# First layer norm of an eight-batch adaLN transformer block: GpSimd start-up and the two-slot `n1` rotation

A Trainium2 kernel in raw Bass, reviewed for correctness before it was run.

## The reference

~~~python
import numpy as np
import jax
import jax.numpy as jnp
def _softmax(x, axis=-1):
    return jax.nn.softmax(x, axis=axis)
def _gelu(x):
    return jax.nn.gelu(x, approximate=True)
def _silu(x):
    return jax.nn.silu(x)
def _sigmoid(x):
    return jax.nn.sigmoid(x)
def _layernorm(x, axis=-1, eps=1e-05):
    m = jnp.mean(x, axis=axis, keepdims=True)
    v = jnp.var(x, axis=axis, keepdims=True)
    return (x - m) / jnp.sqrt(v + eps)
def _scatter_add(tgt, idx, src, axis=0):
    return tgt.at[idx].add(src)
def _segment_sum(src, seg, n):
    return jax.ops.segment_sum(src, seg, n)
kernel_name = 'mk_adaln_d1_jaxref_r8_e8f9ed'
def setup_inputs(seed: int=0):
    np.random.seed(seed)
    _w = jnp.asarray
    def _L0_attn_setup():
        import jax, jax.numpy as jnp
        import numpy as np
        import math
        B, S, DIM, HEADS = (2, 256, 128, 16)
        def _alibi_slopes(n_heads):
            def pow2_slopes(n):
                start = 2 ** (-2 ** (-(math.log2(n) - 3)))
                return [start * start ** i for i in range(n)]
            if math.log2(n_heads).is_integer():
                slopes = pow2_slopes(n_heads)
            else:
                closest = 2 ** math.floor(math.log2(n_heads))
                slopes = pow2_slopes(closest)
                slopes += pow2_slopes(2 * closest)[0::2][:n_heads - closest]
            return np.asarray(slopes, dtype=np.float32).reshape(n_heads, 1, 1)
        key = jax.random.key(seed)
        k1, k2, k3 = jax.random.split(key, 3)
        x = jax.random.normal(k1, (B, S, DIM), dtype=jnp.float32)
        W_qkv = jax.random.normal(k2, (3 * DIM, DIM), dtype=jnp.float32) * 0.02
        W_o = jax.random.normal(k3, (DIM, DIM), dtype=jnp.float32) * 0.02
        return {'x': x, 'W_qkv': W_qkv, 'W_o': W_o}
    _L0_attn_in = _L0_attn_setup()
    def _L0_ffn_setup():
        import jax, jax.numpy as jnp
        import numpy as np
        NUM_EXPERTS = 8
        HIDDEN = 128
        D_FF = 512
        SCALE = 0.8
        SPARSITY = 0.1
        def _perturb_attractive(w, scale=SCALE, sparsity=SPARSITY):
            a = jnp.abs(w)
            flat = a.ravel()
            n = flat.shape[0]
            k = max(1, int(n * sparsity / 2))
            s = jnp.sort(flat)
            thr_bot = s[k - 1]
            thr_top = s[n - k]
            tier = jnp.where(a >= thr_top, -1.0, jnp.where(a <= thr_bot, 1.0, 0.0))
            return w + scale * w * tier
        def _stack_expert_params(w):
            pw = _perturb_attractive(w)
            return jnp.concatenate([w[None], jnp.broadcast_to(pw, (NUM_EXPERTS - 1,) + w.shape)], axis=0)
        key = jax.random.key(seed)
        ks = jax.random.split(key, 6)
        B, S, H, F, E = (2, 256, HIDDEN, D_FF, NUM_EXPERTS)
        return {'x': jax.random.normal(ks[0], (B, S, H), dtype=jnp.float32), 'W1': jax.random.normal(ks[1], (H, F), dtype=jnp.float32) * (1.0 / np.sqrt(H)), 'b1': jax.random.normal(ks[2], (F,), dtype=jnp.float32) * 0.02, 'W2': jax.random.normal(ks[3], (F, H), dtype=jnp.float32) * (1.0 / np.sqrt(F)), 'b2': jax.random.normal(ks[4], (H,), dtype=jnp.float32) * 0.02, 'ln_gamma': jnp.ones((H,), dtype=jnp.float32), 'ln_beta': jnp.zeros((H,), dtype=jnp.float32), 'Wr': jax.random.normal(ks[5], (H, E), dtype=jnp.float32) * (1.0 / np.sqrt(H)), 'br': jnp.zeros((E,), dtype=jnp.float32)}
    _L0_ffn_in = _L0_ffn_setup()
    _L0_c = _w((lambda *s: np.random.randn(*s).astype(np.float32) * 0.05)(8, 128))
    _L0_wmod = _w((lambda *s: np.random.randn(*s).astype(np.float32) * 0.05)(128, 6 * 128) * 128 ** (-0.5))
    _d = {'L0_attn_x': _L0_attn_in['x'], 'L0_attn_W_qkv': _L0_attn_in['W_qkv'], 'L0_attn_W_o': _L0_attn_in['W_o'], 'L0_ffn_W1': _L0_ffn_in['W1'], 'L0_ffn_b1': _L0_ffn_in['b1'], 'L0_ffn_W2': _L0_ffn_in['W2'], 'L0_ffn_b2': _L0_ffn_in['b2'], 'L0_ffn_ln_gamma': _L0_ffn_in['ln_gamma'], 'L0_ffn_ln_beta': _L0_ffn_in['ln_beta'], 'L0_ffn_Wr': _L0_ffn_in['Wr'], 'L0_ffn_br': _L0_ffn_in['br'], 'L0_c': _L0_c, 'L0_wmod': _L0_wmod}
    _x0 = _d['L0_attn_x']
    _d['L0_attn_x'] = jax.random.normal(jax.random.fold_in(jax.random.key(seed), 1), (8, 256, 128), dtype=_x0.dtype)
    del _x0
    return _d
def reference(L0_attn_x, L0_attn_W_qkv, L0_attn_W_o, L0_ffn_W1, L0_ffn_b1, L0_ffn_W2, L0_ffn_b2, L0_ffn_ln_gamma, L0_ffn_ln_beta, L0_ffn_Wr, L0_ffn_br, L0_c, L0_wmod):
    def _L0_attn_ref(x, W_qkv, W_o):
        import jax, jax.numpy as jnp
        import numpy as np
        import math
        B, S, DIM, HEADS = (2, 256, 128, 16)
        def _alibi_slopes(n_heads):
            def pow2_slopes(n):
                start = 2 ** (-2 ** (-(math.log2(n) - 3)))
                return [start * start ** i for i in range(n)]
            if math.log2(n_heads).is_integer():
                slopes = pow2_slopes(n_heads)
            else:
                closest = 2 ** math.floor(math.log2(n_heads))
                slopes = pow2_slopes(closest)
                slopes += pow2_slopes(2 * closest)[0::2][:n_heads - closest]
            return np.asarray(slopes, dtype=np.float32).reshape(n_heads, 1, 1)
        b, s, d = x.shape
        h = HEADS
        hd = d // h
        scale = hd ** (-0.5)
        qkv = x @ W_qkv.T
        q, k, v = jnp.split(qkv, 3, axis=-1)
        q = q.reshape(b, s, h, hd).transpose(0, 2, 1, 3)
        k = k.reshape(b, s, h, hd).transpose(0, 2, 1, 3)
        v = v.reshape(b, s, h, hd).transpose(0, 2, 1, 3)
        scores = jnp.einsum('bhqd,bhkd->bhqk', q, k) * scale
        pos = jnp.arange(s)
        rel = (pos[None, :] - pos[:, None]).astype(scores.dtype)
        slopes = jnp.asarray(_alibi_slopes(h))
        scores = scores - slopes * rel
        causal_mask = pos[None, :] > pos[:, None]
        scores = jnp.where(causal_mask, jnp.finfo(scores.dtype).min, scores)
        weights = jax.nn.softmax(scores, axis=-1)
        out = jnp.einsum('bhqk,bhkd->bhqd', weights, v)
        out = out.transpose(0, 2, 1, 3).reshape(b, s, d)
        return out @ W_o.T
    def _L0_ffn_ref(x, W1, b1, W2, b2, ln_gamma, ln_beta, Wr, br):
        import jax, jax.numpy as jnp
        import numpy as np
        NUM_EXPERTS = 8
        HIDDEN = 128
        D_FF = 512
        SCALE = 0.8
        SPARSITY = 0.1
        def _perturb_attractive(w, scale=SCALE, sparsity=SPARSITY):
            a = jnp.abs(w)
            flat = a.ravel()
            n = flat.shape[0]
            k = max(1, int(n * sparsity / 2))
            s = jnp.sort(flat)
            thr_bot = s[k - 1]
            thr_top = s[n - k]
            tier = jnp.where(a >= thr_top, -1.0, jnp.where(a <= thr_bot, 1.0, 0.0))
            return w + scale * w * tier
        def _stack_expert_params(w):
            pw = _perturb_attractive(w)
            return jnp.concatenate([w[None], jnp.broadcast_to(pw, (NUM_EXPERTS - 1,) + w.shape)], axis=0)
        mu = jnp.mean(x, axis=-1, keepdims=True)
        var = jnp.mean(jnp.square(x - mu), axis=-1, keepdims=True)
        h = (x - mu) * jax.lax.rsqrt(var + 1e-05) * ln_gamma + ln_beta
        logits = jnp.einsum('bsh,he->bse', h, Wr) + br
        probs = jax.nn.softmax(logits, axis=-1)
        W1s = _stack_expert_params(W1)
        b1s = _stack_expert_params(b1)
        W2s = _stack_expert_params(W2)
        b2s = _stack_expert_params(b2)
        pre = jnp.einsum('bsh,ehf->besf', x, W1s) + b1s[None, :, None, :]
        act = jax.nn.gelu(pre)
        y = jnp.einsum('besf,efh->besh', act, W2s) + b2s[None, :, None, :]
        out = jnp.einsum('bse,besh->bsh', probs, y)
        return out
    x = L0_attn_x
    mod = (_silu(L0_c) @ L0_wmod).reshape(L0_c.shape[0], 6, 1, -1)
    sa, ca, ga, sb, cb, gb = (mod[:, 0], mod[:, 1], mod[:, 2], mod[:, 3], mod[:, 4], mod[:, 5])
    ga = (2 * (ga >= 0) - 1) * jnp.maximum(jnp.abs(ga), 0.25)
    gb = (2 * (gb >= 0) - 1) * jnp.maximum(jnp.abs(gb), 0.25)
    h = _layernorm(x, axis=-1) * (1 + ca) + sa
    x = x + ga * _L0_attn_ref(h, L0_attn_W_qkv, L0_attn_W_o)
    h = _layernorm(x, axis=-1) * (1 + cb) + sb
    x = x + gb * _L0_ffn_ref(h, L0_ffn_W1, L0_ffn_b1, L0_ffn_W2, L0_ffn_b2, L0_ffn_ln_gamma, L0_ffn_ln_beta, L0_ffn_Wr, L0_ffn_br)
    return x
_drawn_inputs = setup_inputs
def setup_inputs(seed=0):
    import zlib
    import numpy as np
    out = dict(_drawn_inputs(seed))
    spreads = {'L0_ffn_ln_gamma': (1.0, 0.6), 'L0_ffn_ln_beta': (0.0, 2.0), 'L0_ffn_br': (0.0, 2.0)}
    factors = {'L0_attn_W_qkv': 8.0,
     'L0_attn_W_o': 8.0,
     'L0_ffn_b1': 26.916,
     'L0_ffn_b2': 8.0,
     'L0_ffn_Wr': 3.939}
    for name, (base, spread) in spreads.items():
        noise = np.random.default_rng([zlib.crc32(name.encode()), seed]).standard_normal(out[name].shape)
        drawn = base * np.exp(spread * noise) if base else spread * noise
        out[name] = jnp.asarray(drawn.astype(out[name].dtype))
    for name, factor in factors.items():
        out[name] = (out[name] * factor).astype(out[name].dtype)
    return out
~~~

## The kernel before

This version produced NaN or inf:

~~~text
NonfiniteError: bank6 has 32768 nan elements, 100%
~~~

Parts that the change does not touch are left out, as marked.

~~~python
from contextlib import ExitStack
import math
import numpy as np
import concourse.bass as bass
from concourse import mybir
F32 = mybir.dt.float32
BF16 = mybir.dt.bfloat16
U32 = mybir.dt.uint32
ALU = mybir.AluOpType
ACT = mybir.ActivationFunctionType
AX = mybir.AxisListType
P = 128
B, S, D = 8, 256, 128
NH, HD = 16, 8
NBLK = S // P
FF = 512
NC = FF // P
NE = 8
G = 4
HG = NH // G
NPART = 3
R_PROD = NPART * NPART * HD
R_BIAS = 6
R_MAX = 2
R_S = R_PROD + R_BIAS
R_E = R_S + R_MAX
E_LAG = 6
T_FIRST = -9
AT_N1, AT_T, AT_QK, AT_SPLIT, AT_V = -9, -7, -6, -5, -4
AT_NMT = G
OWN_SPLIT = 2
AT_OT, AT_Y = E_LAG + G + 1, E_LAG + G + 2
NBITS = 31
NEG = -1.0e30
EPS = 1e-5
ROTS = 4
K_STAT = int(P * FF * 0.1 / 2)
K_B1 = int(FF * 0.1 / 2)
K_B2 = int(D * 0.1 / 2)
ROWS_STEP, VEC_STEP, WO_STEP = -7, -3, 5
ROW_DMAS = 4
T_END = AT_Y + G * (B - 1) + 1
LN1_AT = {-9: 1, -4: 2, 0: 3, 1: 4, 2: 5, 3: 6, 4: 7}
LN_STAT_AT = {30: 0, 33: 1, 36: 2}
LN_USE_AT = {32: 0, 34: 1, 37: 2}
LN_NEXT_AT = {33: 0, 35: 1, 38: 2}
W1_STEP, W2_STEP = 31, 35
B1_STEP, B1_USE = 0, 36
FFN_STEP = E_LAG + B * G
FIRST_STEP = B * G + 1
NF = 4
assert T_END - FFN_STEP - 1 == NC // 2 and NBITS <= W1_STEP and AT_Y + G * 5 < B1_USE
NPAIR = B // 2
POOL_SETS = 14
def adaln_block(nc, x, w_qkv, w_o, w1, b1, w2, b2, gamma, beta, wr, br, c, wmod,
                k_const, q_const, ident_c, probe_c, parts_dram, rows_dram, out):
    with ExitStack() as ctx:
        def sb(name, shape, dt=F32):
            return ctx.enter_context(nc.sbuf_tensor(name, shape, dt))
        def sem(name):
            return ctx.enter_context(nc.semaphore(name))
# ... lines 62 to 107 left out
        PT = sb("PT", [P, 2, 3, HG * P])
        U = sb("U", [P, 2, S])
        rden = sb("rden", [P, NBLK, HG])
        A = sb("A", [P, 2, NBLK, D])
        AT = sb("AT", [P, S])
        msk = sb("msk", [P, 3, FF], BF16)
        acc = sb("acc", [P, 4])
        ktab = sb("ktab", [P, 4])
        cond = sb("cond", [P, 4], U32)
        cur = sb("cur", [P, 4], U32)
        cand = sb("cand", [P, 4], U32)
        nxt = sb("nxt", [P, 4], U32)
        probe = sb("probe", [P, NBITS + 1, 4], U32)
        nm1 = sb("nm1", [P, B * NBLK])
        n2 = sb("n2", [P, 4, D])
        h2 = sb("h2", [P, NPAIR, 4, D])
        h2T = sb("h2T", [P, 2, 4 * P])
        mv3 = sb("mv3", [P, B * NBLK, 2])
        ve3 = sb("ve3", [P, B * NBLK])
        rs3 = sb("rs3", [P, B * NBLK])
        lgT = sb("lgT", [NE, 4 * P])
        lg = sb("lg", [P, 4, NE])
        lt = sb("lt", [P, 4, NE])
        ex = sb("ex", [P, 4, NE])
        eul = sb("eul", [P, 4, NE])
        lmax = sb("lmax", [P, 4])
        esum = sb("esum", [P, 4])
        esum1 = sb("esum1", [P, 4])
        pr = sb("pr", [P, 2, 2, 4])
        hid = sb("hid", [P, 2, NC, 4 * P])
        yt = sb("yt", [P, 2, 4, D])
        ob = sb("ob", [P, 2, 4, D])
        b2a = sb("b2a", [P, D])
        b2t = sb("b2t", [P, D])
        b2m = sb("b2m", [P, 2, P], BF16)
        rmask = hid.rearrange("p a c t -> p (a c t)").bitcast(BF16).rearrange("p (m k c t) -> p m k c t", m=2, k=2, c=NC)[:, 1]
        rtmp = sb("rtmp", [P, NC])
        yt_flat = yt.rearrange("p a i d -> p (a i d)")
        wqkv_in = yt_flat[:, 0:3 * D].rearrange("p (j d) -> p j d", j=3)
        wo_in = yt_flat[:, 3 * D:4 * D]
        wmod_sb = ob.rearrange("p a i d -> p (a i d)")[:, 0:6 * D]
        rows = lgT.rearrange("e (r d) -> e r d", r=4)
        rowt = n2[0:B, 0:2, :]
        beta_w = n2[:, 2, :]
        b1a = b1_bc
        banks = [ctx.enter_context(nc.psum_tensor(f"bank{i}", [P, 512], F32)) for i in range(8)]
        psS, psE, psO, psU, psQ, psX = banks[0:2], banks[2:4], banks[4], banks[5], banks[6], banks[7]
        x_in = [sem(f"x_in{b}") for b in range(B)]
        names = ["qkvw_in", "c_in", "ident_in", "wmod_in", "vec_in", "w1_in", "w2_in", "const_in", "bc_in", "probe_in", "mask_set",
                 "pool_set", "dve_set", "act_set", "pe_set",
                 "ln_stat", "ln_rstd", "neg_mean", "n1_done", "t_done", "h1_done", "qk_done", "v_done", "v_out",
                 "hi_done", "res_done", "mid_done", "split_done", "s_done", "max_done", "nmT_done", "nmhi_done",
                 "nmlo_done", "e_done", "exp_done", "sel_done", "pv_done", "u_done", "ut_done",
                 "rd_done", "a_done", "at_done", "at_out", "y_done", "x2_done", "rows_out",
                 "wog_done", "cand_done", "m_dve", "m_act",
                 "tot_done", "cond_done", "nxt_done", "ln2_stat", "ln2_rstd", "h2_done", "ln3_stat", "ln3_rstd",
                 "h2T_psum", "h2T_done", "lgT_done", "lgT_out", "lg_psum", "lg_read", "logit_done", "ex_done",
                 "f1_done", "f2_done", "gelu_done", "y_read", "ob_done", "pert_done", "b1p_done",
                 "b1abs_done", "b1m_done", "b1rank", "b2m_done", "b2rank", "b2p_done", "dve_self", "pool_self", "act_self"]
        q = {n: sem(n) for n in names}
        part_w = [sem(f"part_w{i}") for i in range(2)]
        stack_in = [sem(f"stack_in{i}") for i in range(ROTS)]
        rows_in = [sem(f"rows_in{i}") for i in range(ROW_DMAS)]
        stored = [sem(f"stored{i}") for i in range(2)]
        mrow_in = [sem(f"mrow_in{i}") for i in range(2)]
        psF = (psS[0], psS[1], psQ, psE[0])
        assert len(psF) == NF
        block = ctx.enter_context(nc.Block())
        ROT = lambda b: b % ROTS
        def batch_at(t, offset):
            k = t - offset
            return k // G if k % G == 0 and 0 <= k // G < B else None
        def lagged(t, lag):
            k = t - lag
            return (k // G, k % G, k) if 0 <= k < B * G else (None, None, None)
        def sel_bit(t):
            return t if 0 <= t < NBITS else None
        SETS = {}
        count = 0
        for name, k in (("sil1", 1), ("sil2", 1), ("silu", 1), ("wq", 1), ("wk", 1), ("wv", 1), ("wo", 1), ("sa", 1),
                        ("modT", 1), ("absg", 1), ("maxg", 1), ("sgn", 1), ("sgn2", 1), ("gates", 1), ("cb", 1),
                        ("rows", 1), ("cols", 1), ("wrg", 1), ("beta", 1), ("gs", 1), ("all", 1)):
            count += k
            SETS[name] = count
        @block.sync
        def _(sp):
            sp.dma_start(c_in[:, :], c).then_inc(q["c_in"], 16)
            sp.dma_start(x_all[:, 0], x[0].rearrange("(i p) d -> p i d", p=P)).then_inc(x_in[0], 16)
            sp.dma_start(wmod_sb[:, :], wmod).then_inc(q["wmod_in"], 16)
            sp.dma_start(x_all[:, 1], x[1].rearrange("(i p) d -> p i d", p=P)).then_inc(x_in[1], 16)
            sp.dma_start(w1_sb[:, :], w1).then_inc(q["w1_in"], 16)
            sp.dma_start(w2_sb[:, :, :], w2.rearrange("(c p) d -> p c d", p=P)).then_inc(q["w2_in"], 16)
            sp.dma_start(x_all[:, 2], x[2].rearrange("(i p) d -> p i d", p=P)).then_inc(x_in[2], 16)
            sp.dma_start(b1_bc[:, :], b1.partition_broadcast(P)).then_inc(q["bc_in"], 16)
            sp.dma_start(b2_bc[:, :], b2.partition_broadcast(P)).then_inc(q["bc_in"], 16)
            sp.dma_start(vecs[0:NC, :], b1.rearrange("(c p) -> c p", p=P)).then_inc(q["vec_in"], 16)
            for r, vec in enumerate((b2, gamma, beta)):
                sp.dma_start(vecs[NC + r:NC + r + 1, :], vec.rearrange("(a n) -> a n", a=1)).then_inc(q["vec_in"], 16)
            sp.dma_start(probe.rearrange("p n c -> p (n c)"), probe_c.partition_broadcast(P)).then_inc(q["probe_in"], 16)
            sp.dma_start(wr_sb[:, :], wr).then_inc(q["vec_in"], 16)
            sp.dma_start(br_bc[:, :], br.partition_broadcast(P)).then_inc(q["vec_in"], 16)
            def rot(a):
                return a.rearrange("r (h t) -> r h t", h=NH).unsqueeze(1).broadcast_to([a.shape[0], ROTS, NH, S])
            sp.dma_start(Qs[R_PROD:R_S], rot(q_const)).then_inc(q["const_in"], 16)
            sp.dma_start(Ks[R_PROD:R_E], rot(k_const)).then_inc(q["const_in"], 16)
            def load_rows():
                sp.wait_ge(q["dve_set"], SETS["rows"])
                sp.dma_start(rows_dram, rows[:, :, :]).then_inc(q["rows_out"], 16)
                sp.wait_ge(q["rows_out"], 16)
                for i in range(ROW_DMAS):
                    bs = slice(i * B // ROW_DMAS, (i + 1) * B // ROW_DMAS)
                    sp.dma_start(rows_bc[:, bs].rearrange("p b r d -> p (b r d)"),
                                 rows_dram[bs].rearrange("b r d -> (b r d)").partition_broadcast(P)).then_inc(rows_in[i], 16)
            def stack(b):
                i = b % 2
                sp.wait_ge(q["split_done"], b + 1)
                sp.dma_start(parts_dram[b, 0:6].rearrange("s p t -> p s t"), part8[:, i]).then_inc(part_w[i], 16)
                sp.dma_start(parts_dram[b, 6:8].rearrange("s p t -> p s t"), part8[:, i, 3:5]).then_inc(part_w[i], 16)
                if b >= ROTS:
                    sp.wait_ge(q["e_done"], 3 * G * (b - ROTS + 1))
                sp.wait_ge(part_w[i], 32 * (b // 2 + 1))
                for stack_t, first, turn in ((Qs, 0, 0), (Ks, NPART, P * S)):
                    part = parts_dram[b, first:first + NPART].rearrange("s (d h) t -> (s d) (h t)", d=HD)
                    three = bass.AP(tensor=part.tensor, offset=part.offset,
                                    ap=[list(part.ap[0]), [turn, NPART], [1, NH * S]])
                    sp.dma_start(stack_t[0:R_PROD, ROT(b)].rearrange("r h t -> r (h t)"), three).then_inc(stack_in[ROT(b)], 16)
            def mrows(b):
                sp.wait_ge(q["nmlo_done"], b + 1)
                sp.dma_start(Qs[R_S:R_S + 1, ROT(b)], nmT[:, b % 2, 0, :]).then_inc(mrow_in[b % 2], 16)
                sp.dma_start(Qs[R_S + 1:R_E, ROT(b)], nmT[:, b % 2, 1, :]).then_inc(mrow_in[b % 2], 16)
            for t in range(T_FIRST, T_END):
                b = batch_at(t, AT_NMT)
                if b is not None:
                    mrows(b)
                b = batch_at(t, AT_SPLIT)
                if b is not None:
                    stack(b)
                    if b == 1:
                        load_rows()
            for p in range(NPAIR - 1):
                sp.wait_ge(q["ob_done"], p + 1)
                sp.dma_start(out[2 * p:2 * p + 2].rearrange("b (i t) d -> t (b i) d", t=P), ob[:, p % 2]).then_inc(stored[p % 2], 16)
            for k in range(2):
                sp.wait_ge(q["ob_done"], NPAIR + k)
                sp.dma_start(out[B - 2 + k].rearrange("(i t) d -> t i d", t=P),
                             ob[:, (NPAIR - 1) % 2, NBLK * k:NBLK * (k + 1)]).then_inc(stored[(NPAIR - 1) % 2], 16)
            sp.wait_ge(stored[0], 16 * 2)
            sp.wait_ge(stored[1], 16 * 3)
        @block.gpsimd
        def _(gp):
            gp.memset(ones_b[:, :], 1.0).then_inc(q["pool_set"], 1)
            gp.memset(ones_f[:, :], 1.0).then_inc(q["pool_set"], 1)
            gp.memset(mask5[:, 0:HG, :], 0.0).then_inc(q["pool_set"], 1)
            gp.memset(mhalf[:, :], -0.5).then_inc(q["pool_set"], 1)
            for i in range(4):
                gp.memset(Vx[:, i], 1.0).then_inc(q["pool_set"], 1)
            gp.memset(beta_w[:, :], 1.0).then_inc(q["pool_set"], 1)
            for col, k in enumerate((K_STAT - 1, P * FF - K_STAT,
                                     2 * (P * FF - K_STAT) - P * FF, 2 * (K_STAT - 1) - P * FF)):
                gp.memset(ktab[:, col:col + 1], float(k)).then_inc(q["pool_set"], 1)
            def rstd(n0, n1_, k):
                gp.wait_ge(q["ln_stat"], k)
                gp.tensor_scalar(ve1[:, n0:n1_], mv1[:, n0:n1_, 1], EPS, None, op0=ALU.add).then_inc(q["pool_self"], 1)
                gp.tensor_scalar(nm1[:, n0:n1_], mv1[:, n0:n1_, 0], -1.0, None, op0=ALU.mult).then_inc(q["neg_mean"], 1)
                gp.wait_ge(q["pool_self"], k)
                gp.tensor_tensor(rs1[:, n0:n1_], ve1[:, n0:n1_], mhalf[:, n0:n1_], op=ALU.pow).then_inc(q["ln_rstd"], 1)
            def normal(b):
                gp.wait_ge(q["neg_mean"], b + 1)
                gp.wait_ge(q["ln_rstd"], b + 1)
                if b >= 2:
                    gp.wait_ge(q["t_done"], b - 1)
                for i in range(NBLK):
                    k = 2 * b + i
                    last = gp.tensor_scalar(n1[:, b % 2, i, :], x_all[:, b, i, :], nm1[:, k:k + 1], rs1[:, k:k + 1],
                                            op0=ALU.add, op1=ALU.mult)
                last.then_inc(q["n1_done"], 1)
            def lower_parts(b):
                i = b % 2
                gp.wait_ge(q["res_done"], b + 1)
                if b >= 2:
                    gp.wait_ge(part_w[i], 32 * (b // 2))
                gp.tensor_copy(part8[:, i, 1:5:3, :], resid[:, :, :]).then_inc(q["mid_done"], 1)
                gp.wait_ge(q["mid_done"], b + 1)
                gp.tensor_tensor(part8[:, i, 2:6:3, :], resid[:, :, :], part8[:, i, 1:5:3, :], op=ALU.subtract).then_inc(q["split_done"], 1)
            def gate(b):
                if b == 0:
                    gp.wait_ge(q["pe_set"], 6)
                gp.wait_ge(rows_in[b * ROW_DMAS // B], 16)
                gp.tensor_tensor(woTg[:, b, :], woT[:, :], rows_bc[:, b, 0, :], op=ALU.mult).then_inc(q["wog_done"], 1)
            own = [B]
            def deviation(ready, p, ve, mv, rs, done):
                ks = slice(4 * p, 4 * p + 4)
                own[0] += 1
                gp.wait_ge(q[ready], p + 1)
                gp.tensor_scalar(ve[:, ks], mv[:, ks, 1], EPS, None, op0=ALU.add).then_inc(q["pool_self"], 1)
                gp.wait_ge(q["pool_self"], own[0])
                gp.tensor_tensor(rs[:, ks], ve[:, ks], mhalf[:, ks], op=ALU.pow).then_inc(q[done], 1)
            def second_ln(p):
                deviation("ln2_stat", p, ve1, mv1, rs1, "ln2_rstd")
            def router_ln(p):
                deviation("ln3_stat", p, ve3, mv3, rs3, "ln3_rstd")
            def c_exp(p):
                gp.wait_ge(q["logit_done"], p + 1)
                gp.tensor_tensor(ex[:, :, :], eul[:, :, :], lg[:, :, :], op=ALU.pow).then_inc(q["ex_done"], 1)
            gp.memset(eul[:, :, :], math.e).then_inc(q["pool_set"], 1)
            gp.wait_ge(q["pool_set"], POOL_SETS)
            rstd(0, NBLK, 1)
            gp.wait_ge(q["ident_in"], 16)
            gp.tensor_copy(mask5[:, HG, :], ident[:, :]).then_inc(q["mask_set"], 1)
            gp.affine_select(out=mask5[:, 0:HG, :], in_=mask5[:, 0:HG, :], compare_op=ALU.is_ge, fill=NEG, base=0,
                             pattern=[[0, HG], [-1, P]], channel_multiplier=1).then_inc(q["mask_set"], 1)
            def bias_masks(i):
                gp.wait_ge(q["b1abs_done"], 1)
                for k in (2 * i, 2 * i + 1):
                    gp.tensor_scalar(rmask[:, k % 2, k // 2], b1a[:, :], colsa[:, k // 2:k // 2 + 1], None,
                                     op0=(ALU.is_gt, ALU.is_lt)[k % 2]).then_inc(q["b1m_done"], 1)
            for t in range(T_FIRST, T_END):
                b, g, e = lagged(t, E_LAG)
                if b is not None:
                    for j in range(3):
                        gp.wait_ge(q["exp_done"], 3 * e + j + 1)
                        if j == 0:
                            v = PT[:, e % 2, 0].rearrange("p (h q) -> p h q", h=HG)
                        else:
                            v = PT[:, e % 2, j].rearrange("p (h q) -> p h q", h=2)[:, :, 0:P]
                        gp.affine_select(out=v, in_=v, compare_op=ALU.is_ge, fill=0.0, base=0,
                                         pattern=[[0, v.shape[1]], [1, P]], channel_multiplier=-1).then_inc(q["sel_done"], 1)
                b = batch_at(t, AT_N1)
                if b:
                    normal(b)
                b = batch_at(t, AT_SPLIT)
                if b is not None and b >= OWN_SPLIT:
                    lower_parts(b)
                if t in LN1_AT:
                    b = LN1_AT[t]
                    rstd(NBLK * b, NBLK * (b + 1), b + 1)
                if 0 <= t - WO_STEP < B:
                    gate(t - WO_STEP)
                if 0 <= t - B1_STEP < NC:
                    bias_masks(t - B1_STEP)
                if t in LN_STAT_AT:
                    second_ln(LN_STAT_AT[t])
                if t - 1 in LN_NEXT_AT:
                    router_ln(LN_NEXT_AT[t - 1])
                if t == FFN_STEP:
                    c_exp(0)
            second_ln(NPAIR - 1)
            router_ln(NPAIR - 1)
            for p in range(1, NPAIR):
                c_exp(p)
        @block.scalar
        def _(act):
            act.dma_start(ident[:, :], ident_c).then_inc(q["ident_in"], 16)
            act.dma_start(wqkv_in[:, :, :], w_qkv.rearrange("(j p) d -> p j d", p=P)).then_inc(q["qkvw_in"], 16)
            act.dma_start(wo_in[:, :], w_o).then_inc(q["qkvw_in"], 16)
            act.wait_ge(q["pe_set"], 1)
            act.activation(c_e[:, :], psQ[:, 0:B], ACT.Exp, scale=-1.0).then_inc(q["act_set"], 1)
            for b in range(3, B):
                act.dma_start(x_all[:, b], x[b].rearrange("(i p) d -> p i d", p=P)).then_inc(x_in[b], 16)
            act.wait_ge(q["w1_in"], 16)
            act.activation(w1a[:, :], w1_sb[:, :], ACT.Abs).then_inc(q["act_set"], 1)
            act.wait_ge(q["w2_in"], 16)
            act.activation(w2a[:, :], w2_sb.rearrange("p c d -> p (c d)"), ACT.Abs).then_inc(q["act_set"], 1)
            def exp_unit(t, j):
                b, g, e = lagged(t, E_LAG)
                if b is None:
                    return
                u = 3 * e + j
                act.wait_ge(q["e_done"], u + 1)
                if e >= 2 and j == 0:
                    act.wait_ge(q["pv_done"], e - 1)
                act.activation(PT[:, e % 2, j], psE[u % 2][:, :], ACT.Exp).then_inc(q["exp_done"], 1)
            def sign_counts(n):
                act.wait_ge(q["cand_done"], n + 1)
                if n:
                    act.wait_ge(q["tot_done"], n)
                for col, w in ((2, w1a), (3, w2a)):
                    act.activation(msk[:, 2], w[:, :], ACT.Sign, bias=cand[:, col:col + 1].bitcast(F32),
                                   scale=-(1.0 - 2.0 ** -24), accum_out=acc[:, col:col + 1]).then_inc(q["m_act"], 1)
            def c_act_h(p):
                act.wait_ge(q["h2T_psum"], p + 1)
                if p >= 2:
                    act.wait_ge(q["f1_done"], 4 * 2 * (p - 1))
                    act.wait_ge(q["lgT_done"], p - 1)
                act.activation(h2T[:, p % 2], (psE[1] if p else psX)[:, :], ACT.Copy).then_inc(q["h2T_done"], 1)
            def c_act_l(p):
                act.wait_ge(q["lgT_done"], p + 1)
                if p:
                    act.wait_ge(q["lg_psum"], p)
                act.activation(lgT[:, :], (psE[1] if p else psX)[0:NE, :], ACT.Copy).then_inc(q["lgT_out"], 1)
            def gelus(n):
                p, w = n // 2, n % 2
                for ch in range(NC):
                    act.wait_ge(q["f1_done"], 4 * n + ch + 1)
                    if n >= 2 and ch == 0:
                        act.wait_ge(q["f2_done"], n - 1)
                    if n == 1 and ch == 0:
                        act.wait_ge(q["b1p_done"], 1)
                    bias = b1p[:, ch:ch + 1] if w else cols[:, ch:ch + 1]
                    act.activation(hid[:, n % 2, ch, :], psF[(4 * n + ch) % NF][:, :], ACT.Gelu_apprx_tanh,
                                   bias=bias).then_inc(q["gelu_done"], 1)
            for t in range(T_FIRST, T_END):
                if sel_bit(t) is not None:
                    sign_counts(t)
                b = batch_at(t, AT_OT)
                if b is not None:
                    act.wait_ge(q["at_done"], b + 1)
                    if b:
                        act.wait_ge(q["y_done"], b)
                    act.activation(AT[:, :], psU[:, 0:S], ACT.Copy).then_inc(q["at_out"], 1)
                exp_unit(t, 0)
                b, g, e = lagged(t, E_LAG + 1)
                if b is not None:
                    act.wait_ge(q["pv_done"], e + 1)
                    if e >= 2:
                        act.wait_ge(q["ut_done"], e - 1)
                    act.activation(U[:, e % 2], psO[:, 0:S], ACT.Copy).then_inc(q["u_done"], 1)
                b = batch_at(t, AT_NMT)
                if b is not None:
                    act.wait_ge(q["nmT_done"], b + 1)
                    if b >= 2:
                        act.wait_ge(mrow_in[b % 2], 32 * (b // 2))
                    act.activation(nmT[:, b % 2, 0, :], psO[0:NH, 0:S], ACT.Copy).then_inc(q["nmhi_done"], 1)
                exp_unit(t, 1)
                exp_unit(t, 2)
                b = batch_at(t, AT_T)
                if b is not None:
                    act.wait_ge(q["t_done"], b + 1)
                    if b >= 2:
                        act.wait_ge(q["v_done"], b - 1)
                    if b == 0:
                        act.wait_ge(q["dve_set"], SETS["modT"])
                    act.activation(h1T[:, b % 2], psQ[:, 0:S], ACT.Identity, scale=modT[:, 1, b:b + 1],
                                   bias=modT[:, 0, b:b + 1]).then_inc(q["h1_done"], 1)
                b = batch_at(t, AT_QK)
                if b is not None:
                    act.wait_ge(q["qk_done"], b + 1)
                    if b >= 2:
                        act.wait_ge(part_w[b % 2], 32 * (b // 2))
                    act.activation(part8[:, b % 2, 0:4:3, :], psQ.rearrange("p (a t) -> p a t", a=2),
                                   ACT.Copy).then_inc(q["hi_done"], 1)
                b = batch_at(t, AT_V)
                if b is not None:
                    act.wait_ge(q["v_done"], b + 1)
                    if b == 0:
                        act.wait_ge(q["pool_set"], POOL_SETS)
                    if b >= 4:
                        act.wait_ge(q["pv_done"], G * (b - 3))
                    act.activation(Vx[:, b % 4, :, :, 0:HD],
                                   psQ[:, 0:S].rearrange("p (i h d) -> p i h d", i=NBLK, h=NH),
                                   ACT.Copy).then_inc(q["v_out"], 1)
                if t == FIRST_STEP:
                    c_act_h(0)
                if t == FIRST_STEP + 1:
                    c_act_l(0)
                if t == FFN_STEP:
                    gelus(0)
            for n in range(1, 2 * NPAIR):
                gelus(n)
                if n % 2 and n // 2 + 1 < NPAIR:
                    c_act_h(n // 2 + 1)
                    c_act_l(n // 2 + 1)
        @block.tensor
        def _(pe):
            mm = nc.tensor.matmul
            tr = nc.tensor.transpose
            pe.wait_ge(q["c_in"], 16)
            pe.wait_ge(q["ident_in"], 16)
            tr(psQ[:, 0:B], c_in[:, :], ident[0:B, 0:B]).then_inc(q["pe_set"], 1)
            pe.wait_ge(q["qkvw_in"], 32)
            for j in range(3):
                tr(psS[0][:, j * P:(j + 1) * P], wqkv_in[:, j, :], ident[:, :])
            tr(psS[0][:, 3 * P:4 * P], wo_in[:, :], ident[:, :]).then_inc(q["pe_set"], 1)
            pe.wait_ge(q["dve_set"], SETS["silu"])
            pe.wait_ge(q["wmod_in"], 16)
            for j in range(2):
                last = mm(psE[0][:, j * B:(j + 1) * B], wmod_sb[:, j * D:(j + 1) * D], c_s[:, :], start=True, stop=True)
            last.then_inc(q["pe_set"], 1)
            mm(psE[1][0:B, 0:512], c_s[:, :], wmod_sb[:, 2 * D:6 * D], start=True, stop=True).then_inc(q["pe_set"], 1)
            def vectors():
                pe.wait_ge(q["vec_in"], 16 * 6)
                tr(psS[1][:, 0:NC + 3], vecs[:, :], ident[0:NC + 3, 0:NC + 3]).then_inc(q["pe_set"], 1)
            def router_sums():
                pe.wait_ge(q["pool_set"], POOL_SETS)
                pe.wait_ge(q["dve_set"], SETS["beta"])
                mm(psO[:, 0:NE], beta_w[:, :], wrg[:, :], start=True, stop=True)
                mm(psO[:, NE:2 * NE], woTg[:, 0, :], wr_sb[:, :], start=True, stop=True).then_inc(q["pe_set"], 1)
            def s_unit(t, j):
                b, g, m = lagged(t, 0)
                if b is None:
                    return
                u, r, bank = 3 * m + j, ROT(b), psS[(3 * m + j) % 2]
                if m == 0 and j == 0:
                    pe.wait_ge(q["const_in"], 16 * 2)
                    pe.wait_ge(q["mask_set"], 2)
                    pe.wait_ge(q["dve_set"], SETS["cols"])
                if g == 0 and j == 0:
                    pe.wait_ge(stack_in[r], 32 * (b // ROTS + 1))
                if u >= 2:
                    pe.wait_ge(q["max_done"], u - 1)
                if j == 0:
                    mm(bank[:, :], mask5[:, HG, :], mask5[:, 0:HG, :].rearrange("p h k -> p (h k)"), start=True, stop=False, skip_group_check=True)
                    for i in range(HG):
                        h = HG * g + i
                        last = mm(bank[:, i * P:(i + 1) * P], Qs[0:R_S, r, h, 0:P], Ks[0:R_S, r, h, 0:P],
                                  start=False, stop=True, skip_group_check=True)
                else:
                    mm(bank.rearrange("p (h k) -> p h k", h=2)[:, :, P:S], mask5[:, HG, :], mask5[:, 0:2, :],
# ... lines 516 to 1075 left out
_INS = [("L0_attn_x", "x"), ("L0_attn_W_qkv", "w_qkv"), ("L0_attn_W_o", "w_o"), ("L0_ffn_W1", "w1"), ("L0_ffn_b1", "b1"),
        ("L0_ffn_W2", "w2"), ("L0_ffn_b2", "b2"), ("L0_ffn_ln_gamma", "gamma"), ("L0_ffn_ln_beta", "beta"),
        ("L0_ffn_Wr", "wr"), ("L0_ffn_br", "br"), ("L0_c", "c"), ("L0_wmod", "wmod")]
def kernel(**inputs):
# ... lines 1080 to 1084 left out
    args = [nc.dram_tensor(n, a.shape, mybir.dt.from_np(a.dtype), kind="ExternalInput").ap() for n, a in arrays.items()]
    parts = nc.dram_tensor("parts", [B, 8, P, S], BF16, kind="Internal").ap()
    rows = nc.dram_tensor("rows_out", [B, 4, D], F32, kind="Internal").ap()
    out = nc.dram_tensor("out_0", [B, S, D], F32, kind="ExternalOutput").ap()
# ... lines 1089 to 1093 left out
~~~

## The change

The GpSimd stream normalises each batch into a two-slot buffer `n1`, which TensorE transposes and ScalarE modulates into `h1T`. Batch 0 is handled in the prologue, straight after its reciprocal deviation is computed by `rstd(0, NBLK, 1)`, so the pipeline can start before the causal mask is built. Batches 1 to 7 follow inside the step loop at `AT_N1`, four steps apart.

~~~diff
--- before.py
+++ after.py
@@ -311,8 +311,9 @@
                 gp.tensor_tensor(ex[:, :, :], eul[:, :, :], lg[:, :, :], op=ALU.pow).then_inc(q["ex_done"], 1)
             gp.memset(eul[:, :, :], math.e).then_inc(q["pool_set"], 1)
             gp.wait_ge(q["pool_set"], POOL_SETS)
             rstd(0, NBLK, 1)
+            normal(0)
             gp.wait_ge(q["ident_in"], 16)
             gp.tensor_copy(mask5[:, HG, :], ident[:, :]).then_inc(q["mask_set"], 1)
             gp.affine_select(out=mask5[:, 0:HG, :], in_=mask5[:, 0:HG, :], compare_op=ALU.is_ge, fill=NEG, base=0,
                              pattern=[[0, HG], [-1, P]], channel_multiplier=1).then_inc(q["mask_set"], 1)
~~~

## The check

The check is the build for the chip, then a run in the instruction-level simulator with its race detector on. The run must end, and the outputs must be finite and agree with the reference within bounds. The ways it can end:

A. it passes
B. a data race: two accesses to the same memory (SBUF, PSUM or DRAM) that nothing orders, a PSUM bank conflict among them
C. a semaphore race: a wait that different increments can meet, or an increment or clear that is not ordered with a wait and can change what the wait sees
D. deadlock or hang: instructions wait on each other for ever, whether the build finds the cycle, the simulator stops, or the run times out
E. NaN or inf turns up in an output or on the way
F. wrong values: finite, but they differ from the reference by more than the check allows
G. a read of memory that was never written or still holds another tile's data, or an access out of bounds
H. the build refuses the kernel: no space, an operand or instruction that the hardware rules do not allow, or a check of the builder such as low-precision accumulation
I. the chip stops the program with an error

## The review, before the run

**What failed before.** The loop has `b = batch_at(t, AT_N1)` followed by `if b:`. At t = -9 this gives b = 0, which is false, so the visible GpSimd stream never wrote batch 0 into `n1[:, 0]`. The report of 32768 NaNs equals 128 × 256, the size of `psQ[:, 0:S]`, and `psQ` is bank 6. That fits a transpose of an unwritten slot. Had `rs1` or `nm1` been bad, that buffer would have been the likelier one to be named. The hidden VectorE code therefore does not write that slot early enough either.

**Semaphore counts for the new call.** `normal(0)` waits for `neg_mean >= 1` and `ln_rstd >= 1`. `rstd(0, NBLK, 1)` has just issued one increment of each, so neither wait can block for ever. `n1_done` now gets 1 for batch 0 and reaches 8 after `normal(7)`. Before, `normal(1)` supplied the first count, so a consumer waiting for b + 1 was one batch late. `pool_self` is untouched by `normal`. It reaches 8 after the `rstd` calls with k = 1..8, matching `own = [B]`.

**Operands.** `nm1[:, 0:2]` and `rs1[:, 0:2]` come from GpSimd itself. The Trainium skill's "GPSIMD Engine Reference" says consecutive Pool instructions are no barrier between cores; the two waits cover this. `mhalf` is covered by `gp.wait_ge(q["pool_set"], POOL_SETS)`: 4 + 4 + 1 + 4 + 1 memsets make 14.

**Input data.** `normal` does not wait on `x_in[0]`. The order passes through `gp.wait_ge(q["ln_stat"], k)`, because VectorE must have read `x_all[:, 0]` to produce `mv1`. Batches 1 to 7 use the same route. This rests on left-out code.

**Slot reuse.** `normal(0)` is the first writer of slot 0, so it needs no release. `normal(2)` waits for `t_done >= 1`, which is the transpose of batch 0. Only the second instruction of the pair increments `n1_done`. Both are in order on one engine, and every later batch does the same.

**Deadlock.** The new call sits before `gp.wait_ge(q["ident_in"], 16)` and the mask work. It waits only on GpSimd's own increments, so it adds no cross-engine edge. `mask_set` still reaches 2, and `s_unit` waits for it only at t = 0.

**Schedule after batch 0.** `normal(b)` runs at t = -9 + 4b. `LN1_AT` computes batch 1 at -9, batch 2 at -4, batch 3 at 0 and batch 7 at 4, each ahead of its use. The last `normal` is at t = 19. `second_ln(0)` at t = 30 is the first reuse of `ve1` and `rs1`, after the last `normal` in program order.

**Visible neighbours checked.**
- `stack(4)` waits for `e_done >= 12`, which batch 0 supplies over t = 6..9, before step 11.
- `part_w` takes 32 per batch on each parity, and its waits use full totals.
- `vec_in` sums to 96 over six transfers and is waited for in full.
- `stored` takes 2 and 3 transfers, matching the final waits.
- `rmask` lies in `hid[:, 1]`, and `gelus(1)` waits for `b1p_done` before overwriting it.
- `gate(0)` waits for `pe_set >= 6`, after `router_sums` has read `woTg[:, 0, :]`.

**Numerics.** `(x + (-mean)) * rstd` with EPS added to the variance matches the reference layer norm. The two pointer scalars are columns `k = 2*b + i`, here 0 and 1.

**Least trust.** The earlier run stopped near the first modulated transpose, so that failure shows nothing about the later stages. The left-out VectorE and TensorE streams hold the wait for `n1_done` and the `ln_stat` producer. A second fault there would surface only now. The `if b:` test reads as a design in which batch 0 was always meant for the prologue, which the new line supplies.

Chances: A 0.82, B 0.04, C 0.01, D 0.03, E 0.03, F 0.04, G 0.01, H 0.01, I 0.01.

Forecast: A

## The result

The version failed with a data race.

~~~text
RaceCondition: Single-core race (core 0)
WRITE(msk) without proper synchronization with prior op WRITE(msk) which is Activation instruction #17, but this WRITE is only synchronized with Activation instructions through #16.
Prior Instruction I-585 : ACT Activation wait:S[cand_done]>=1 out=[dt.bfloat16@msk_set+1024:[[1536, 128], [1, 512]], dt.float32@acc_set+2:[[4, 128], [1, 1]]] in=[dt.float32@w1a_set:[[512, 128], [1, 512]], dt.float32@cand_set+2:[[4, 128], [1, 1]], -0.9999999403953552, 0] func=ActivationFunctionType.Sign  update:S[m_act]++1
Current Instruction I-586 : ACT Activation out=[dt.bfloat16@msk_set+1024:[[1536, 128], [1, 512]], dt.float32@acc_set+3:[[4, 128], [1, 1]]] in=[dt.float32@w2a_set:[[512, 128], [1, 512]], dt.float32@cand_set+3:[[4, 128], [1, 1]], -0.9999999403953552, 0] func=ActivationFunctionType.Sign  update:S[m_act]++1
~~~

## The repair

A later version passed the same check. Against the failing version:

~~~diff
--- before.py
+++ after.py
@@ -104,19 +104,19 @@
         Ks = sb("Ks", [R_E, ROTS, NH, S], BF16)
         Vx = sb("Vx", [P, 4, NBLK, NH, 32])
         nmax = sb("nmax", [P, 2, NBLK, NH])
         nmT = sb("nmT", [NH, 2, R_MAX, S], BF16)
         PT = sb("PT", [P, 2, 3, HG * P])
         U = sb("U", [P, 2, S])
         rden = sb("rden", [P, NBLK, HG])
         A = sb("A", [P, 2, NBLK, D])
         AT = sb("AT", [P, S])
-        msk = sb("msk", [P, 3, FF], BF16)
+        msk = sb("msk", [P, 4, FF], BF16)
         acc = sb("acc", [P, 4])
         ktab = sb("ktab", [P, 4])
         cond = sb("cond", [P, 4], U32)
         cur = sb("cur", [P, 4], U32)
         cand = sb("cand", [P, 4], U32)
         nxt = sb("nxt", [P, 4], U32)
         probe = sb("probe", [P, NBITS + 1, 4], U32)
         nm1 = sb("nm1", [P, B * NBLK])
         n2 = sb("n2", [P, 4, D])
@@ -131,31 +131,31 @@
         ex = sb("ex", [P, 4, NE])
         eul = sb("eul", [P, 4, NE])
         lmax = sb("lmax", [P, 4])
         esum = sb("esum", [P, 4])
         esum1 = sb("esum1", [P, 4])
         pr = sb("pr", [P, 2, 2, 4])
         hid = sb("hid", [P, 2, NC, 4 * P])
         yt = sb("yt", [P, 2, 4, D])
         ob = sb("ob", [P, 2, 4, D])
-        b2a = sb("b2a", [P, D])
         b2t = sb("b2t", [P, D])
         b2m = sb("b2m", [P, 2, P], BF16)
         rmask = hid.rearrange("p a c t -> p (a c t)").bitcast(BF16).rearrange("p (m k c t) -> p m k c t", m=2, k=2, c=NC)[:, 1]
         rtmp = sb("rtmp", [P, NC])
         yt_flat = yt.rearrange("p a i d -> p (a i d)")
         wqkv_in = yt_flat[:, 0:3 * D].rearrange("p (j d) -> p j d", j=3)
         wo_in = yt_flat[:, 3 * D:4 * D]
         wmod_sb = ob.rearrange("p a i d -> p (a i d)")[:, 0:6 * D]
         rows = lgT.rearrange("e (r d) -> e r d", r=4)
         rowt = n2[0:B, 0:2, :]
         beta_w = n2[:, 2, :]
         b1a = b1_bc
+        b2a = n2[:, 3, :]
         banks = [ctx.enter_context(nc.psum_tensor(f"bank{i}", [P, 512], F32)) for i in range(8)]
         psS, psE, psO, psU, psQ, psX = banks[0:2], banks[2:4], banks[4], banks[5], banks[6], banks[7]
         x_in = [sem(f"x_in{b}") for b in range(B)]
         names = ["qkvw_in", "c_in", "ident_in", "wmod_in", "vec_in", "w1_in", "w2_in", "const_in", "bc_in", "probe_in", "mask_set",
                  "pool_set", "dve_set", "act_set", "pe_set",
                  "ln_stat", "ln_rstd", "neg_mean", "n1_done", "t_done", "h1_done", "qk_done", "v_done", "v_out",
                  "hi_done", "res_done", "mid_done", "split_done", "s_done", "max_done", "nmT_done", "nmhi_done",
                  "nmlo_done", "e_done", "exp_done", "sel_done", "pv_done", "u_done", "ut_done",
                  "rd_done", "a_done", "at_done", "at_out", "y_done", "x2_done", "rows_out",
@@ -377,19 +377,19 @@
                 act.wait_ge(q["e_done"], u + 1)
                 if e >= 2 and j == 0:
                     act.wait_ge(q["pv_done"], e - 1)
                 act.activation(PT[:, e % 2, j], psE[u % 2][:, :], ACT.Exp).then_inc(q["exp_done"], 1)
             def sign_counts(n):
                 act.wait_ge(q["cand_done"], n + 1)
                 if n:
                     act.wait_ge(q["tot_done"], n)
                 for col, w in ((2, w1a), (3, w2a)):
-                    act.activation(msk[:, 2], w[:, :], ACT.Sign, bias=cand[:, col:col + 1].bitcast(F32),
+                    act.activation(msk[:, col], w[:, :], ACT.Sign, bias=cand[:, col:col + 1].bitcast(F32),
                                    scale=-(1.0 - 2.0 ** -24), accum_out=acc[:, col:col + 1]).then_inc(q["m_act"], 1)
             def c_act_h(p):
                 act.wait_ge(q["h2T_psum"], p + 1)
                 if p >= 2:
                     act.wait_ge(q["f1_done"], 4 * 2 * (p - 1))
                     act.wait_ge(q["lgT_done"], p - 1)
                 act.activation(h2T[:, p % 2], (psE[1] if p else psX)[:, :], ACT.Copy).then_inc(q["h2T_done"], 1)
             def c_act_l(p):
                 act.wait_ge(q["lgT_done"], p + 1)
~~~

## Which parts matter

Each of these was run through the same check:

- only the part of the repair at lines 113 to 113 (from `msk = sb("msk", [P, 3, FF], BF16)`) of the failing version: was refused by the build ("AssertionError: ran out of SBUF while allocating tensor b2m (dt.bfloat16[128, 2, 128]); need 512B, have 320B (base=229024, top=229344) /   line 1091, in kernel: adaln_block(nc, *args, parts, rows, out) /   line 142, in adaln_block: b2m = sb("b2m", [P, 2, P], BF16)")
- only the part of the repair at lines 153 to 153 (from `banks = [ctx.enter_context(nc.psum_tensor(f"bank{i}", [P, 512], F32)) `) of the failing version: failed with a data race, as before
- only the part of the repair at lines 386 to 386 (from `act.activation(msk[:, 2], w[:, :], ACT.Sign, bias=cand[:, col:col + 1]`) of the failing version: was refused by the build ("IndexError: index 3 for dimension 1 is out of range [0, 3) for [128, 3, 512]. Note bass does not support negative indexing. /   line 1091, in kernel: adaln_block(nc, *args, parts, rows, out) /   line 359, in adaln_block: @block.scalar")
- the repair without its part at lines 113 to 113 (from `msk = sb("msk", [P, 3, FF], BF16)`) of the failing version: was refused by the build ("IndexError: index 3 for dimension 1 is out of range [0, 3) for [128, 3, 512]. Note bass does not support negative indexing. /   line 1091, in kernel: adaln_block(nc, *args, parts, rows, out) /   line 359, in adaln_block: @block.scalar")
- the repair without its part at lines 140 to 140 (from `b2a = sb("b2a", [P, D])`) of the failing version: was refused by the build ("AssertionError: ran out of SBUF while allocating tensor b2m (dt.bfloat16[128, 2, 128]); need 512B, have 320B (base=229024, top=229344) /   line 1092, in kernel: adaln_block(nc, *args, parts, rows, out) /   line 142, in adaln_block: b2m = sb("b2m", [P, 2, P], BF16)")
- the repair without its part at lines 386 to 386 (from `act.activation(msk[:, 2], w[:, :], ACT.Sign, bias=cand[:, col:col + 1]`) of the failing version: failed with a data race, as before

## Why

**The fault.** It lies in the ScalarE function `sign_counts`, which the change did not touch:

`for col, w in ((2, w1a), (3, w2a)):`
`act.activation(msk[:, 2], w[:, :], ACT.Sign, ...`

Both trips of this inner loop write the same plane, `msk[:, 2]`. The waits on `cand_done` and `tot_done` stand above the loop, so nothing separates the two activations. Each increments `m_act`, but the second does not wait for the first one's increment.

**How the message comes about.** I-585 waits for `cand_done >= 1`. The code waits for `n + 1`, so n = 0, and `sel_bit` makes that step t = 0. Its accumulator output is `acc_set+2`, so it is the trip with col = 2. I-586 writes `acc_set+3`, the trip with col = 3, and its line shows no wait.

Both list the output `msk_set+1024` with row length 1536. In elements that is 2 × 512 of 3 × 512, which is plane 2 in full. The checker does not take ScalarE's program order as completion. I-586 is known to follow ScalarE's instructions only through #16, and I-585 is #17. The two accumulator columns differ, so only `msk` is reported.

**Relation to the change.** The same lines were in the earlier version, whose run stopped on NaN in `bank6`. The added `normal(0)` let the run get as far as step 0. It exposed the race and did not create it.

**What removes it.** Two lines do this together: `msk = sb("msk", [P, 4, FF], BF16)` and `act.activation(msk[:, col], ...`. The two activations now write planes 2 and 3. The runs of parts show that both lines are needed:

- Without the index change, the race returns as before.
- Without the fourth plane, the build refuses index 3.

**What only makes room.** The extra plane costs 512 × 2 = 1024 B per partition. With `b2a` still allocated, `b2m` needs 512 B and 320 B are left. Deleting `b2a = sb("b2a", [P, D])` frees 128 × 4 = 512 B, and the run without that deletion ran out of SBUF.

The line `b2a = n2[:, 3, :]` gives the name a home in an existing buffer. Alone it left the race as before. The repair without that line was not run. Neither `b2a` line bears on the order of the two activations.

**Cure or silence.** The overlap itself is gone, so this is a cure. A later trip writes each plane again. For n ≥ 1 the wait on `tot_done` stands before the first activation, and the repaired run found no race there. What raises `tot_done` is left out.

A smaller candidate needs no SBUF: `act.wait_ge(q["m_act"], 2 * n + 1)` between the two activations. It is not run, and it counts on no left-out line raising `m_act`.

**What is not settled.** No visible line reads `msk[:, 2]`. Its role as mere scratch for `accum_out` is therefore likely but not shown, because lines 516 to 1075 are left out. No run shows whether the failing version's values would have been right.

## On a chip

Probably only the checker objects: the visible code gives each activation its own `acc` column and never reads `msk[:, 2]`, so the order of the two scratch writes would not change a count. This rests on the code and is not run on a chip. The Trainium skill's "VectorE: DVE Perf Modes" measures stale same-engine reads after writes, a ScalarE accumulator output among them, but says nothing of two overlapping ScalarE writes.

## The review in hindsight

The review explained the earlier NaN well and closed the new call correctly. The step that went wrong is where it placed the remaining risk: "The left-out VectorE and TensorE streams hold the wait for `n1_done` and the `ln_stat` producer. A second fault there would surface only now." It saw that later stages were unproven and checked some visible neighbours, yet named only hidden code as the place for a second fault.

The list under "Visible neighbours checked" never mentions `sign_counts`, `msk`, `acc` or `m_act`, all of which were in view. It checked parts of the visible ScalarE stream, such as `gelus(1)`, but not this one.

Three visible facts pointed to the fault before any run. The destination `msk[:, 2]` does not depend on `col`, while `bias` and `accum_out` do. Both waits stand outside the inner loop. `msk` has three planes, whereas `acc`, `cand` and `ktab` have four columns. Laying the two elementwise output operands side by side gives identical bytes and no wait between them.

The forecast was A at 0.82, with 0.04 on B.

## What to carry to other kernels

When a change repairs a fault that stopped the run early, the code after that point has not been proven by that run, so review every visible stream afresh. Treat the elementwise output of an operation wanted only for its accumulator as a real write: two such operations into one scratch region, on one engine with no wait between them, were reported as a race. In a loop that indexes some operands by the loop variable, look for the output operand that is not indexed. Before adding a scratch plane, count its bytes: here 1024 B per partition did not fit until another buffer was folded away.
